# A change to a kernel

A Trainium2 kernel in raw Bass. Each change is traced through the code before it is run; then its result is given, and at the end why.

## The inputs

The reference program's inputs, by name, type and shape:

~~~text
L0_attn_a_hidden_states: float32 [16, 1024, 256]
L0_attn_a_Wq: float32 [256, 256]
L0_attn_a_Wk: float32 [256, 256]
L0_attn_a_Wv: float32 [256, 256]
L0_attn_a_Wb: float32 [256, 4]
L0_attn_a_conv_q_w: float32 [256, 4]
L0_attn_a_conv_k_w: float32 [256, 4]
L0_attn_a_conv_v_w: float32 [256, 4]
L0_attn_a_local_w: float32 [256, 7]
L0_attn_a_mid_w: float32 [256, 25]
L0_attn_a_r_w1: float32 [312, 624]
L0_attn_a_r_b1: float32 [624]
L0_attn_a_r_w2: float32 [624, 16]
L0_attn_a_r_b2: float32 [16]
L0_attn_a_mix_w: float32 [4, 64]
L0_attn_a_onorm_w: float32 [64]
L0_attn_a_Wo: float32 [256, 256]
L0_attn_b_w_qkv: float32 [768, 256]
L0_attn_b_w_out: float32 [256, 256]
L0_ffn_slot_init: float32 [64, 256]
L0_ffn_slot_scale: float32 [64, 1]
L0_ffn_w1: float32 [128, 512]
L0_ffn_b1: float32 [128]
L0_ffn_w2: float32 [64, 128]
L0_ffn_b2: float32 [64]
L0_ffn_gru_wih: float32 [768, 256]
L0_ffn_gru_whh: float32 [768, 256]
L0_ffn_gru_bih: float32 [768]
L0_ffn_gru_bhh: float32 [768]
L0_ffn_wv: float32 [256, 256]
L0_ffn_bv: float32 [256]
L0_ffn_wo: float32 [256, 256]
L0_ffn_bo: float32 [256]
L0_ffn_tau: float32 [1]
~~~

## The kernel

This version passes the check below. Parts that the changes do not touch are left out, as marked.

~~~python
from collections import namedtuple
from contextlib import ExitStack
import numpy as np
import concourse.bass as bass
from concourse import mybir
ALU = mybir.AluOpType
ACT = mybir.ActivationFunctionType
AX = mybir.AxisListType
F32 = mybir.dt.float32
BF16 = mybir.dt.bfloat16
P = 128
SEQS, L, D = 16, 1024, 256
T = L // P
HALVES = D // P
BANK = 512
NB = L // BANK
H, DH = 4, 64
# ... lines 18 to 20 left out
MID_STEPS, LOCAL_STEPS = -(-MID // SHIFTS), -(-LOCAL // SHIFTS)
PAD = SHIFTS * (MID_STEPS - 1)
PATHS = 4
FEATS = 14 * H
HID = 2 * (D + FEATS)
HC = -(-HID // P)
HLAST = HID - (HC - 1) * P
# ... lines 28 to 34 left out
CHUNK = 32
BLOCKS = P // CHUNK
def chain_of(eng, sem):
    count = [0]
    def settle(ins):
        count[0] += 1
        ins.then_inc(sem, 1)
        eng.wait_ge(sem, count[0])
    return settle
def bc(ap, n):
    return ap.unsqueeze(len(ap.shape)).to_broadcast(list(ap.shape) + [n])
# ... lines 46 to 49 left out
def clear(nc, s):
    nums = [x.num for x in s]
    nc.sync.sem_clear(range(min(nums), max(nums) + 1))
    nc.all_engine_barrier()
def setup(nc, w, k, ps, s):
    with ExitStack() as tmp:
        def sb(name, shape, dt=F32):
            return tmp.enter_context(nc.sbuf_tensor(name, shape, dt))
# ... lines 58 to 119 left out
            def _(pool):
                nc.gpsimd.memset(mean64[:], 1.0 / SLOTS).then_inc(s.const, 1)
                nc.gpsimd.memset(k.mhalf[:], -0.5).then_inc(s.const, 1)
                nc.gpsimd.memset(k.xn[:, :, D:D + 1], 1.0).then_inc(s.const, 1)
# ... lines 124 to 189 left out
def layer_norm(nc, k, ps, s, x, load=None):
    with nc.Block() as block:
        if load is not None:
            @block.sync
            def _(sp):
                sp.dma_start(x[:], load).then_inc(s.x_in, 16)
        @block.vector
        def _(dve):
# ... lines 198 to 206 left out
            nc.vector.tensor_scalar(k.vare[:], k.mv[:, :, 1], EPS, None, ALU.add).then_inc(s.var, 1)
# ... lines 208 to 215 left out
        def _(pool):
            pool.wait_ge(s.var, 1)
            nc.gpsimd.tensor_tensor(k.rstd[:], k.vare[:], k.mhalf[:, 0:T], ALU.pow).then_inc(s.rstd, 1)
        @block.tensor
        def _(pe):
            for n in range(NB):
                for a in range(HALVES):
                    for i in range(BANK // P):
                        t = n * (BANK // P) + i
                        pe.wait_ge(s.xn, t + 1)
                        last = nc.tensor.transpose(ps[:, HALVES * n + a, i * P:(i + 1) * P],
                                                   k.xn[:, t, a * P:(a + 1) * P], k.ident[:])
                    last.then_inc(s.turned, 1)
        @block.scalar
        def _(act):
            for n in range(NB):
                act.wait_ge(s.turned, HALVES * n + 1)
                nc.scalar.activation(k.xnT[:, 0, n * BANK:(n + 1) * BANK], ps[:, HALVES * n, :], ACT.Copy)
    clear(nc, s)
def project_and_convolve(nc, k, m, rep, pre, vT, acc, ps, s):
    outs = [vT, m.kT, m.qT]
    sq = [x[:].rearrange("p t d -> p (t d)").rearrange("p (a l) -> p a l", a=HALVES) for x in (m.local_tm, m.mid_tm)]
    with nc.Block() as block:
        @block.gpsimd
        def _(pool):
            nc.gpsimd.memset(pre[:, :, :, 0:3], 0.0).then_inc(s.padded, 1)
            pool.wait_ge(s.padded, 1)
            nc.gpsimd.memset(rep[:, :, 0:PAD + SHIFTS - 1], 0.0).then_inc(s.padded, 1)
        @block.sync
        def _(sp):
            sp.wait_ge(s.padded, 2)
            sp.wait_ge(s.silu, HALVES)
            for sh in range(SHIFTS):
                for g in range(P // CG):
                    sp.dma_start(rep[CG * sh:CG * (sh + 1), g::P // CG, PAD + sh:PAD + L],
                                 vT[CG * g:CG * (g + 1), :, 0:L - sh]).then_inc(s.rep, 16)
            sp.wait_ge(s.rep, 16 * SHIFTS * (P // CG))
        @block.tensor
        def _(pe):
# ... lines 255 to 265 left out
            for t in range(T):
                for c in range(HALVES):
                    last = nc.tensor.matmul(ps[:, 4, t * H:(t + 1) * H], k.xnT[:, c, t * P:(t + 1) * P],
                                            k.wb[:, c, :], start=(t == 0 and c == 0), stop=(c == HALVES - 1),
                                            skip_group_check=True)
# ... lines 271 to 292 left out
        def _(act):
            def evacuate(i):
                for a in range(HALVES):
                    for n in range(NB):
# ... lines 297 to 300 left out
                        nc.scalar.activation(pre[:, i % 2, a, 3 + n * BANK:3 + (n + 1) * BANK], ps[:, u % 4, :],
                                             ACT.Copy).then_inc(s.pre, 1)
# ... lines 303 to 316 left out
            for u in range(T // 2):
                act.wait_ge(s.turned, u + 1)
                nc.scalar.activation(m.v_tm[:, 2 * u:2 * u + 2, :].rearrange("p t d -> p (t d)"), ps[:, u, :],
                                     ACT.Copy).then_inc(s.tm, 1)
# ... lines 321 to 355 left out
def long_convolutions(nc, k, m, rep, A, TT, bounce, ps, s):
    Xd = m.delta_tm
# ... lines 358 to 366 left out
    def rows(b):
# ... lines 368 to 370 left out
    with nc.Block() as block:
        @block.gpsimd
        def _(pool):
            nc.gpsimd.memset(X, 0.0).then_inc(s.zeroed, 1)
            pool.wait_ge(s.zeroed, 1)
            nc.gpsimd.memset(X.rearrange("p i j -> p (i j)")[:, 0:CHUNK * CHUNK:CHUNK + 1], 1.0).then_inc(s.zeroed, 1)
            pool.wait_ge(s.zeroed, 2)
            nc.gpsimd.memset(TT, 0.0).then_inc(s.zeroed, 1)
            pool.wait_ge(s.zeroed, 3)
            nc.gpsimd.memset(Xd[:], 0.0).then_inc(s.zeroed, 1)
            nc.gpsimd.tensor_tensor(m.rn[:], m.ss[:], k.mhalf[:].rearrange("p (i n) -> p i n", i=2),
                                    ALU.pow).then_inc(s.rnorm, 1)
        @block.sync
        def _(sp):
            sp.wait_ge(s.a, T)
            for b in range(BLOCKS):
                sp.dma_start(bounce[0, b].rearrange("g r c -> r g c"),
                             heads(A, P)[rows(b), :, rows(b)]).then_inc(s.blocks_out, 16)
# ... lines 389 to 395 left out
            sp.wait_ge(s.zeroed, 4)
# ... lines 397 to 405 left out
        def _(pe):
            for u in range(T // 2):
                if u >= 2:
                    pe.wait_ge(s.a, 2 * (u - 1))
                for j in range(2):
                    t = 2 * u + j
                    for h in range(H):
                        part = slice(DH * (h % 2), DH * (h % 2) + DH)
# ... lines 414 to 418 left out
            for u, (c, a, n) in enumerate(units):
                steps, base = ((MID_STEPS, 0), (LOCAL_STEPS, MID_STEPS))[c]
# ... lines 421 to 445 left out
        def _(act):
            for c, dst in enumerate((m.mid_tm, m.local_tm)):
                for u in range(4 * c, 4 * c + 4):
                    a, n = units[u][1:]
                    act.wait_ge(s.conv, u + 1)
                    nc.scalar.activation(out_cm(a, n * BANK, BANK), ps[:, u % 4, :].rearrange("p (r d) -> p r d", d=D),
                                         ACT.Copy).then_inc(s.evac, 1)
                if c:
                    act.wait_ge(s.inverse_out, 32)
                for v in range(T // 2):
                    act.wait_ge(s.turned, c * (T // 2) + v + 1)
                    nc.scalar.activation(dst[:, 2 * v:2 * v + 2, :].rearrange("p t d -> p (t d)"),
                                         ps[:, 4 + v, :], ACT.Copy).then_inc(s.tm, 1)
        @block.vector
        def _(dve):
            settle = chain_of(dve, s.dve)
            settle(nc.vector.reciprocal(m.negd[:], m.ss[:, 0, :]))
            settle(nc.vector.tensor_tensor(m.negd[:], m.negd[:], m.beta[:], ALU.mult))
            settle(nc.vector.tensor_scalar(m.negd[:], m.negd[:], -1.0, None, ALU.mult))
            for u in range(T // 2):
                dve.wait_ge(s.gram, u + 1)
                for odd in range(2):
                    nc.vector.tensor_tensor(
                        heads(A, P)[:, 2 * u * H + odd:(2 * u + 2) * H:2],
                        ps[:, 4 + 2 * (u % 2) + odd, :].rearrange("p (g n) -> p g n", n=P),
                        bc(m.negd[:, 2 * u * H + odd:(2 * u + 2) * H:2], P), ALU.mult).then_inc(s.a, 1)
            dve.wait_ge(s.zeroed, 2)
            dve.wait_ge(s.blocks, 16)
            for i in range(1, CHUNK):
                settle(nc.vector.tensor_tensor(product[:, 0:i, 0:i], block_a[:, i:i + 1, 0:i].to_broadcast([P, i, i]),
                                               X[:, 0:i, 0:i].rearrange("p j c -> p c j"), ALU.mult))
                last = nc.vector.tensor_reduce(X[:, i, 0:i], product[:, 0:i, 0:i], AX.X, ALU.add)
                if i < CHUNK - 1:
                    settle(last)
                else:
                    last.then_inc(s.inverse, 1)
            dve.wait_ge(s.inverse, 1)
            nc.vector.tensor_copy(XT, X.rearrange("p i j -> p j i")).then_inc(s.inverse, 1)
            dve.wait_ge(s.rnorm, 1)
            settle(nc.vector.tensor_tensor(m.e[:], m.rn[:, 0, :], m.beta[:], ALU.mult))
# ... lines 486 to 694 stand in the diff
        def sb(name, shape):
            return tmp.enter_context(nc.sbuf_tensor(name, shape, F32))
        cross = sb("ro_cross", [P, 2, T, D])
        square = sb("ro_square", [P, 1, T, D])
        F = sb("ro_f", [P, T, FEATS])
        var = sb("ro_var", [P, T, PATHS * H])
        FT = sb("ro_ft", [FEATS, L])
        h1T = sb("ro_h1", [P, HC, L])
        lg = sb("ro_lg", [P, T * H, PATHS])
        red = sb("ro_red", [P, T * H])
        paths = [m.local_tm, m.mid_tm, m.delta_tm, m.v_tm]
# ... lines 706 to 710 left out
        with nc.Block() as block:
            @block.gpsimd
            def _(pool):
                for n, (i, j) in enumerate(pairs):
                    if n >= 2:
                        pool.wait_ge(s.crossed, n - 1)
                    nc.gpsimd.tensor_tensor(cross[:, n % 2], paths[i][:], paths[j][:], ALU.mult).then_inc(s.cross, 1)
            @block.scalar
            def _(act):
# ... lines 720 to 724 left out
                for n in range(NB):
                    act.wait_ge(s.ft_ps, n + 1)
                    nc.scalar.activation(FT[:, n * BANK:(n + 1) * BANK], ps[0:FEATS, n, :], ACT.Copy).then_inc(s.ft, 1)
                for n in range(NB):
                    for c in range(HC):
                        u = n * HC + c
                        rows = P if c < HC - 1 else HLAST
                        act.wait_ge(s.h1_ps, u + 1)
                        nc.scalar.activation(h1T[0:rows, c, n * BANK:(n + 1) * BANK], ps[0:rows, 2 + u % 4, :], ACT.Silu,
                                             bias=k.rb1[0:rows, c:c + 1]).then_inc(s.h1, 1)
# ... lines 735 to 738 left out
            def _(dve):
# ... lines 740 to 768 left out
                nc.vector.tensor_tensor(lg[:], lg[:], bc(red[:], PATHS), ALU.subtract).then_inc(s.shifted, 1)
# ... lines 770 to 775 left out
            def _(pe):
# ... lines 777 to 781 left out
                for n in range(NB):
                    for c in range(HC):
                        u = n * HC + c
                        rows = P if c < HC - 1 else HLAST
# ... lines 786 to 796 left out
                for t in range(T):
                    for c in range(HC):
                        rows = P if c < HC - 1 else HLAST
                        last = nc.tensor.matmul(ps[:, 6, t * H * PATHS:(t + 1) * H * PATHS], h1T[0:rows, c, t * P:(t + 1) * P],
                                                k.rw2[0:rows, c, :], start=(t == 0 and c == 0), stop=(c == HC - 1),
                                                skip_group_check=True)
                last.then_inc(s.logits, 1)
    clear(nc, s)
def mix_and_project(nc, k, m, ps, s):
    with ExitStack() as tmp:
        def sb(name, shape):
            return tmp.enter_context(nc.sbuf_tensor(name, shape, F32))
        part = [sb(f"mi_part{i}", [P, T, D]) for i in range(PATHS)]
# ... lines 810 to 820 left out
        with nc.Block() as block:
            @block.gpsimd
            def _(pool):
                nc.gpsimd.tensor_tensor(by_head(part[2]), by_head(paths[2]), weight(2), ALU.mult).then_inc(s.part, 1)
                pool.wait_ge(s.mixed, 1)
                nc.gpsimd.tensor_tensor(weighted[:], mixed[:], k.mixw[:].unsqueeze(1).to_broadcast([P, T, D]),
                                        ALU.mult).then_inc(s.weighted, 1)
                pool.wait_ge(s.scale_in, 1)
                nc.gpsimd.tensor_tensor(ms[:, 3, :], ms[:, 2, :], k.mhalf[:, 0:T * H], ALU.pow).then_inc(s.scale, 1)
            @block.vector
            def _(dve):
# ... lines 832 to 837 left out
                dve.wait_ge(s.part, 1)
                nc.vector.tensor_tensor(mixed[:], part[0][:], part[2][:], ALU.add).then_inc(s.mixed, 1)
# ... lines 840 to 850 left out
                for u in range(T // 2):
                    rows = slice(2 * u * H, (2 * u + 2) * H)
# ... lines 853 to 862 left out
            def _(act):
                act.wait_ge(s.mixed, 1)
                nc.scalar.activation(flat(sq), flat(mixed), ACT.Square).then_inc(s.square, 1)
                act.wait_ge(s.weighted, 1)
                act.wait_ge(s.sq_free, 1)
                nc.scalar.activation(flat(sq), flat(weighted), ACT.Square).then_inc(s.square, 1)
                for n in range(NB):
                    act.wait_ge(s.turned, HALVES * n + 1)
                    nc.scalar.activation(oT[:, 0, n * BANK:(n + 1) * BANK], ps[:, HALVES * n, :], ACT.Copy).then_inc(s.ot0, 1)
            @block.tensor
            def _(pe):
# ... lines 874 to 881 left out
                for t in range(T):
# ... lines 883 to 885 left out
                    for a in range(HALVES):
                        last = nc.tensor.matmul(ps[:, 4 + t // 2, (t % 2) * D:(t % 2 + 1) * D], oT[:, a, t * P:(t + 1) * P],
                                                k.wo[:, a, :], start=(t % 2 == 0 and a == 0), stop=(a == HALVES - 1),
                                                skip_group_check=True)
# ... lines 890 to 892 left out
def slot_ffn(nc, k, ps, s, tag, store=None):
    with ExitStack() as tmp:
        def sb(name, shape):
            return tmp.enter_context(nc.sbuf_tensor(name, shape, F32))
# ... lines 897 to 911 left out
        with nc.Block() as block:
            @block.tensor
            def _(pe):
# ... lines 915 to 929 left out
                for n in range(NB):
# ... lines 931 to 933 left out
                    last.then_inc(s.at_ps, 1)
# ... lines 935 to 966 left out
            def _(act):
                for n in range(NB):
                    act.wait_ge(s.h_ps, n + 1)
                    nc.scalar.activation(hT[:, n * BANK:(n + 1) * BANK], ps[:, n, :], ACT.Gelu,
                                         bias=k.hbias[:, 0:1]).then_inc(s.h, 1)
                act.wait_ge(s.shifted, 1)
                nc.scalar.activation(alpha[:].rearrange("p t n -> p (t n)"), alpha[:].rearrange("p t n -> p (t n)"),
                                     ACT.Exp).then_inc(s.exp, 1)
                for n in range(NB):
                    act.wait_ge(s.at_ps, n + 1)
                    nc.scalar.activation(alphaT[:, n * BANK:(n + 1) * BANK], ps[0:SLOTS, 4 + n, :],
                                         ACT.Copy).then_inc(s.alphat, 1)
                act.wait_ge(s.rz_in, 1)
                nc.scalar.activation(rz[:], rz[:], ACT.Tanh, scale=0.5).then_inc(s.rz, 1)
                act.wait_ge(s.n_in, 1)
                nc.scalar.activation(new[:], new[:], ACT.Tanh).then_inc(s.n, 1)
            @block.vector
            def _(dve):
# ... lines 985 to 1025 left out
                for u in range(T // 2):
                    dve.wait_ge(s.out, u + 1)
                    xs = k.x1[:, 2 * u:2 * u + 2, :].rearrange("p t d -> p (t d)")
                    nc.vector.tensor_tensor(xs, xs, ps[:, u, :], ALU.add).then_inc(s.x_out, 1)
            if store is not None:
                @block.sync
                def _(sp):
                    sp.wait_ge(s.x_out, T // 2)
                    sp.dma_start(store, k.x1[:]).then_inc(s.stored, 16)
                    sp.wait_ge(s.stored, 16)
    clear(nc, s)
GH = 4
AG = AH // GH
NBUF = 3
# ... lines 1040 to 1046 left out
def softmax_attention(nc, k, ps, s, stacked):
    with ExitStack() as tmp:
        def sb(name, shape, dt=F32):
            return tmp.enter_context(nc.sbuf_tensor(name, shape, dt))
        qs = sb("sa_qs", [P, NBUF, GH, L], BF16)
        ks = sb("sa_ks", [P, NBUF, GH, L], BF16)
# ... lines 1053 to 1059 left out
        with ExitStack() as early:
# ... lines 1061 to 1073 left out
            def max_pe(pe, g, first, n):
# ... lines 1075 to 1079 left out
                for t, j, c in PIECES[first:first + n]:
                    bank = take(pe)
# ... lines 1082 to 1090 left out
            def max_dve(dve, g, first, n):
                for t, j, c in PIECES[first:first + n]:
                    bank = give(dve)
# ... lines 1094 to 1096 left out
            def turn_max_pe(pe, g):
                pe.wait_ge(s.nm, g + 1)
                for n in range(NB):
                    bank = take(pe)
# ... lines 1101 to 1104 left out
            def turn_max_dve(dve, settle, g):
# ... lines 1106 to 1111 left out
                for n in range(NB):
                    bank = give(dve)
# ... lines 1114 to 1140 left out
            def sums_pe(pe, g, st):
                n, kt = STEPS[st]
                off = max(0, kt * P - n * BANK)
                if kt == 0 and g * NB + n:
                    pe.wait_ge(s.o_out, g * NB + n)
# ... lines 1146 to 1152 left out
            def turn_sums_pe(pe, g, n):
                pe.wait_ge(s.o_out, g * NB + n + 1)
                bank = take(pe)
# ... lines 1156 to 1158 left out
            def sums_dve(dve, g, n):
                dve.wait_ge(s.sums, g * len(STEPS) + (n + 1) * (BANK // P) + n * (BANK // P))
                nc.vector.tensor_copy(osb[:], ps[:, 7, :]).then_inc(s.o_out, 1)
            def turn_sums_dve(dve, settle, g, n):
                bank = give(dve).rearrange("p (i j c) -> p i j c", i=BANK // P, j=GH)
# ... lines 1164 to 1170 left out
            with nc.Block() as block:
                @block.gpsimd
                def _(pool):
                    nc.gpsimd.memset(va[:, :, :, AD:AD + 1], 1.0).then_inc(s.const, 1)
                    pool.wait_ge(s.const, 1)
                    nc.gpsimd.memset(ks[NCOMB * AD:QROWS], 1.0).then_inc(s.const, 1)
                    pool.wait_ge(s.const, 2)
                    for u in range(2 * HALVES * NB):
                        i, a, n = u // (HALVES * NB), u // NB % HALVES, u % NB
                        cols = slice(n * BANK, (n + 1) * BANK)
                        pool.wait_ge(s.second, u + 1)
                        nc.gpsimd.tensor_tensor(parts[i][:, 2, a, cols], rest[:, u % 2, :], parts[i][:, 1, a, cols],
                                                ALU.subtract).then_inc(s.third, 1)
                @block.tensor
                def _(pe):
# ... lines 1186 to 1194 left out
                    for t in range(T):
                        for c in range(HALVES):
                            last = nc.tensor.matmul(ps[:, 4 + t // 2, (t % 2) * D:(t % 2 + 1) * D],
                                                    k.xnT[:, c, t * P:(t + 1) * P], k.wqkvT[:, c, 2 * D:3 * D],
                                                    start=(t % 2 == 0 and c == 0), stop=(c == HALVES - 1),
                                                    skip_group_check=True)
# ... lines 1201 to 1220 left out
                def _(act):
                    for u in range(2 * HALVES * NB):
# ... lines 1223 to 1225 left out
                        nc.scalar.activation(parts[i][:, 0, a, cols], ps[:, u % 4, :], ACT.Copy).then_inc(s.first, 1)
                        act.wait_ge(s.rest, u + 1)
                        nc.scalar.activation(parts[i][:, 1, a, cols], rest[:, u % 2, :], ACT.Copy).then_inc(s.second, 1)
                    for u in range(T // 2):
                        act.wait_ge(s.v_ps, u + 1)
                        nc.scalar.activation(va[:, 2 * u:2 * u + 2, :, 0:AD],
                                             ps[:, 4 + u, :].rearrange("p (t h d) -> p t h d", t=2, h=AH),
                                             ACT.Copy).then_inc(s.v_out, 1)
# ... lines 1234 to 1245 left out
                def _(dve):
                    settle = chain_of(dve, s.dve)
                    for u in range(2 * HALVES * NB):
                        i, a, n = u // (HALVES * NB), u // NB % HALVES, u % NB
                        dve.wait_ge(s.first, u + 1)
# ... lines 1251 to 1273 left out
                def _(sp):
# ... lines 1275 to 1283 left out
                    def rows(g):
# ... lines 1285 to 1298 left out
        with nc.Block() as block:
            @block.tensor
            def _(pe):
                for n in range(NB):
                    for a in range(HALVES):
                        for i in range(BANK // P):
                            last = nc.tensor.transpose(ps[:, HALVES * n + a, i * P:(i + 1) * P],
                                                       otm[:, n * (BANK // P) + i, a * P:(a + 1) * P], k.ident[:])
                        last.then_inc(s.turned, 1)
                for t in range(T):
# ... lines 1309 to 1311 left out
                    for a in range(HALVES):
                        last = nc.tensor.matmul(ps[:, 4 + t // 2, (t % 2) * D:(t % 2 + 1) * D], oT[:, a, t * P:(t + 1) * P],
                                                k.woutT[:, a, :], start=(t % 2 == 0 and a == 0), stop=(a == HALVES - 1),
                                                skip_group_check=True)
# ... lines 1316 to 1318 left out
            def _(act):
                for n in range(NB):
                    act.wait_ge(s.turned, HALVES * n + 1)
                    nc.scalar.activation(oT[:, 0, n * BANK:(n + 1) * BANK], ps[:, HALVES * n, :], ACT.Copy).then_inc(s.ot0, 1)
            @block.vector
            def _(dve):
                for n in range(NB):
                    dve.wait_ge(s.turned, HALVES * n + 2)
                    nc.vector.tensor_copy(oT[:, 1, n * BANK:(n + 1) * BANK], ps[:, HALVES * n + 1, :]).then_inc(s.ot1, 1)
                for u in range(T // 2):
                    dve.wait_ge(s.out, u + 1)
                    xs = k.x1[:, 2 * u:2 * u + 2, :].rearrange("p t d -> p (t d)")
                    nc.vector.tensor_tensor(xs, xs, ps[:, 4 + u, :], ALU.add)
        nc.sync.sem_clear(range(stacked[0].num, stacked[-1].num + 1))
        clear(nc, s)
LN_SEMS = "x_in dve var rstd xn turned"
SEMS = {
    "ln": LN_SEMS,
# ... lines 1337 to 1344 stand in the diff
          "values_ps values out x_out stored dve",
    "sa": "const first second third rest qk_ps v_ps v_out ring_ready ring_free nm m_parts m_rows scores exp sums o_out "
          "turned ot0 ot1 out dve",
}
def build(nc, w, y):
    with ExitStack() as ctx:
        def sb(name, shape, dt=F32):
            return ctx.enter_context(nc.sbuf_tensor(name, shape, dt))
        ps = ctx.enter_context(nc.psum_tensor("ps", [P, 8, BANK], F32))
        k = named(
            "Constants",
# ... lines 1356 to 1361 left out
            ident=sb("ident", [P, P]), identb=sb("identb", [P, 4 * P], BF16),
            incl=sb("incl", [P, P]),
# ... lines 1364 to 1374 left out
        stacked = [ctx.enter_context(nc.semaphore(f"sa_stacked{g}")) for g in range(AG)]
        x_view = w["x"].rearrange("b (t p) d -> b p t d", p=P)
        y_view = y.rearrange("b (t p) d -> b p t d", p=P)
        bounce = nc.dram_tensor("bounce", [3, BLOCKS, T * H, CHUNK, CHUNK], F32, kind="Internal").ap()
        setup(nc, w, k, ps, s["su"])
        with nc.Fori(0, SEQS) as b:
            with ExitStack() as first:
                def sf(name, shape):
                    return first.enter_context(nc.sbuf_tensor(name, shape, F32))
                m = named(
                    "DeltaTensors",
                    kT=sf("kT", [P, HALVES, L]), qT=sf("qT", [P, HALVES, L]),
                    v_tm=sf("v_tm", [P, T, D]), k_tm=sf("k_tm", [P, T, D]), ev=sf("ev", [P, T, D]),
                    beta=sf("beta", [P, T * H]), ss=sf("ss", [P, 2, T * H]),
                    rn=sf("rn", [P, 2, T * H]), negd=sf("negd", [P, T * H]), e=sf("e", [P, T * H]),
                    prob=sf("prob", [P, T * H, PATHS]),
                    local_tm=sf("local_tm", [P, T, D]), mid_tm=sf("mid_tm", [P, T, D]),
                    delta_tm=sf("delta_tm", [P, T, D]))
                layer_norm(nc, k, ps, s["ln"], k.x1, load=x_view[b])
                with ExitStack() as inner:
                    pre = inner.enter_context(nc.sbuf_tensor("pre", [P, 2, HALVES, 3 + L], F32))
                    TT = pre[:].rearrange("p i a l -> p (i a l)")[:, 0:T * H * P].rearrange("p (t n) -> p t n", t=T)
                    A = inner.enter_context(nc.sbuf_tensor("A", [P, T, H * P], F32))
                    va = A[:].rearrange("p t n -> p (t n)").rearrange("p (i a l) -> p i a l", i=2, a=HALVES)
# ... lines 1399 to 1406 stand in the diff
            slot_ffn(nc, k, ps, s["ff"], "ffa")
            layer_norm(nc, k, ps, s["ln"], k.x1)
            softmax_attention(nc, k, ps, s["sa"], stacked)
            layer_norm(nc, k, ps, s["ln"], k.x1)
            slot_ffn(nc, k, ps, s["ff"], "ffb", store=y_view[b])
def laid_out(inputs):
    def a(name):
        return np.asarray(inputs[name])
    def lags(w, taps, steps):
        padded = np.zeros((D, SHIFTS * steps), w.dtype)
        padded[:, :taps] = w[:, ::-1]
        return padded.reshape(GROUPS, CG, steps, SHIFTS).transpose(3, 1, 2, 0).reshape(P, steps * GROUPS)
    def rows(v, n):
# ... lines 1420 to 1422 left out
    out = {
# ... lines 1424 to 1427 left out
        "Wo": a(own + "Wo"), "onorm": np.tile(a(own + "onorm_w"), P // DH)[:, None],
        "mixw": rows(a(own + "mix_w"), P),
        "rw1": a(own + "r_w1"), "rb1": a(own + "r_b1"), "rw2": a(own + "r_w2"), "rb2": rows(a(own + "r_b2"), P),
        "ident": np.eye(P, dtype=np.float32),
        "identb": np.tile(np.eye(P, dtype=np.float32), (1, 4)),
        "incl": (j >= i).astype(np.float32),
        "causal": np.where(j > i, NEG, 0.0).astype(np.float32),
        "causalT": np.where(i > j, NEG, 0.0).astype(np.float32),
        "ones2": ((i // DH) == j[:, 0:2]).astype(np.float32),
        "tau": rows(a(ffn + "tau"), P), "slot_init": a(ffn + "slot_init"), "slot_scale": a(ffn + "slot_scale"),
# ... lines 1438 to 1455 left out
~~~

## The check

Each version is built for the chip and then run in the instruction-level simulator with its race detector on. The run must end, and the outputs must be finite and agree with the reference within bounds. A version can fail by a data race, a semaphore race, a deadlock, NaN or inf, wrong values, a read of memory that it has not written, or a refusal by the build. The simulator fills memory that was never written with NaN and refuses most reads of bytes that still belong to an earlier tile. The race detector takes semaphore waits and drains, with what follows from them, as order. Queue order serves between TensorE's matmuls and transposes, except in the row-tile case below; on another engine it does not order a compute instruction's write after an earlier compute instruction's read, whatever the distance. It also counts as data races, when nothing orders them, two engines on one PSUM bank and 32-partition quadrant, reads included; two matmuls from different row tiles of one tiling mode into one bank and quadrant; and two Pool instructions in which different Q7 cores both read or both write the same 16 partitions, the cores being counted from each operand's start partition. A wait on an engine's compute instruction covers its earlier compute instructions. Most reads of SBUF or PSUM bytes last written under another tensor's name are refused, padding included.

## Change 1, to the kernel above

~~~diff
--- before.py
+++ after.py
@@ -486,209 +486,196 @@
             nc.vector.tensor_tensor(m.ev[:].rearrange("p t (h d) -> p (t h) d", h=H),
                                     m.v_tm[:].rearrange("p t (h d) -> p (t h) d", h=H), bc(m.e[:], DH), ALU.mult)
     clear(nc, s)
-def invert_tiles(nc, k, m, A, TT, ps, s):
+def delta_rule(nc, k, m, A, TT, ps, s):
     Xd = m.delta_tm[:].rearrange("p t (h n) -> p (t h) n", n=2 * CHUNK)
-    C, HALF, HP = CHUNK, 2 * CHUNK, H * P
+    C, HALF = CHUNK, 2 * CHUNK
     B0, B1, B2, B3 = (slice(C * b, C * (b + 1)) for b in range(BLOCKS))
     TOP, LOW = slice(0, HALF), slice(HALF, P)
+    KSU, O, ST, KQ, AT_T, L5, L6 = 0, 1, 2, (3, 4), 5, 6, 7
     with ExitStack() as tmp:
         def sb(name, shape):
             return tmp.enter_context(nc.sbuf_tensor(name, shape, F32))
-        AT5 = sb("ib_at5", [P, 2, H, P])
-        AT6 = sb("ib_at6", [HALF, 4, H, HALF])
-        Z = sb("ib_z", [P, 2, H, P])
-        Y6 = sb("ib_y6", [P, 2, H, HALF])
+        AT5 = sb("dr_at5", [P, 2, H, P])
+        AT6 = sb("dr_at6", [HALF, 4, H, HALF])
+        Z = sb("dr_z", [P, 2, H, P])
+        Y6 = sb("dr_y6", [P, 2, H, HALF])
+        S = sb("dr_s", [P, HALVES, P])
+        r = sb("dr_r", [P, 2, D])
+        u = sb("dr_u", [P, 2, D])
+        attnT = sb("dr_attn", [P, 2, H * P])
         def tile(ap, t):
             return ap[:, t, :].rearrange("p (h n) -> p h n", h=H)
-        def bank(b, n):
-            return ps[:, b, 0:H * n].rearrange("p (h n) -> p h n", h=H)
-        def y5(t):
-            return ps[:, 2 + t % 2, 0:H * C].rearrange("p (h n) -> p h n", h=H)
-        def x10(t):
-            return ps[:, 2 + t % 2, H * C:2 * H * C].rearrange("p (h n) -> p h n", h=H)
-        def t01(t):
-            return ps[:, 2 + t % 2, 2 * H * C:4 * H * C].rearrange("p (h n) -> p h n", h=H)
-        stages = [(step, step - 1, step - 2, step - 3, step - 4) for step in range(T + 4)]
+        def bank(b, n, first=0):
+            return ps[:, b, first:first + H * n].rearrange("p (h n) -> p h n", h=H)
+        y5, x10, t01 = bank(L5, C), bank(L5, C, H * C), bank(L5, HALF, 2 * H * C)
+        at, y6, t6 = bank(AT_T, P), bank(L6, HALF), bank(AT_T, HALF)
+        steps = [(step, step - 1, step - 2, step - 3, step - 4, step - 5) for step in range(T + 5)]
         with nc.Block() as block:
             @block.gpsimd
             def _(pool):
                 nc.gpsimd.memset(AT5[:], 0.0).then_inc(s.zeroed, 1)
                 nc.gpsimd.memset(Z[:], 0.0).then_inc(s.zeroed, 1)
+                nc.gpsimd.memset(S[:], 0.0).then_inc(s.zeroed, 1)
             @block.tensor
             def _(pe):
-                for t0, t1, t2, t3, t4 in stages:
-                    if 0 <= t0 < T:
-                        if t0 >= 2:
-                            pe.wait_ge(s.at5, 2 * (t0 - 1))
-                            pe.wait_ge(s.at6, t0 - 1)
+                for t0, t1, t2, t3, t4, t in steps:
+                    if t >= 0:
+                        b = t % 2
+                        if t:
+                            pe.wait_ge(s.attn, 2 * t)
                         for h in range(H):
-                            last = nc.tensor.transpose(bank(t0 % 2, P)[:, h], tile(A, t0)[:, h], k.ident[:])
+                            rows = slice(DH * (h % 2), DH * (h % 2) + DH)
+                            last = nc.tensor.matmul(ps[:, KQ[h % 2], h * P:(h + 1) * P], m.kT[rows, h // 2, t * P:(t + 1) * P],
+                                                    m.qT[rows, h // 2, t * P:(t + 1) * P],
+                                                    start=(h < 2), stop=True, skip_group_check=True)
+                        last.then_inc(s.kq, 1)
+                        if t:
+                            pe.wait_ge(s.state, 2 * t)
+                        for a in range(HALVES):
+                            last = nc.tensor.matmul(ps[:, KSU, a * P:(a + 1) * P], m.kT[:, a, t * P:(t + 1) * P], S[:, a, :],
+                                                    start=(a == 0), stop=True, skip_group_check=True)
+                        last.then_inc(s.ks, 1)
+                    if t0 < T:
+                        if t4 > 0:
+                            pe.wait_ge(s.t6, t4)
+                        elif t0 > 0:
+                            pe.wait_ge(s.at6, t0)
+                        for h in range(H):
+                            last = nc.tensor.transpose(at[:, h], tile(A, t0)[:, h], k.ident[:])
                         last.then_inc(s.at_ps, 1)
+                    if t >= 0:
+                        if t:
+                            pe.wait_ge(s.o_out, t)
+                        for a in range(HALVES):
+                            nc.tensor.matmul(ps[:, O, a * P:(a + 1) * P], m.qT[:, a, t * P:(t + 1) * P], S[:, a, :],
+                                             start=(a == 0), stop=False, skip_group_check=True)
                     if 0 <= t1 < T:
                         pe.wait_ge(s.at5, 2 * (t1 + 1))
-                        if t1 >= 2:
-                            pe.wait_ge(s.x10, t1 - 1)
-                            pe.wait_ge(s.t01, t1 - 1)
-                            pe.wait_ge(s.t23, t1 - 1)
+                        if t1:
+                            pe.wait_ge(s.z, 2 * t1)
+                        if t2 > 0:
+                            pe.wait_ge(s.x10, t2)
+                            pe.wait_ge(s.t01, t2)
+                            pe.wait_ge(s.t23, t2)
                         for h in range(H):
-                            last = nc.tensor.matmul(y5(t1)[:, h], AT5[:, t1 % 2, h, :], Xd[:, t1 * H + h, 0:C],
+                            last = nc.tensor.matmul(y5[:, h], AT5[:, t1 % 2, h, :], Xd[:, t1 * H + h, 0:C],
                                                     start=(h == 0), stop=True, skip_group_check=True)
                         last.then_inc(s.y5_ps, 1)
+                    if t >= 0:
+                        pe.wait_ge(s.r, t + 1)
+                        for h in range(H):
+                            last = nc.tensor.matmul(ps[:, KSU, D + h * DH:D + (h + 1) * DH], TT[:, t, h * P:(h + 1) * P],
+                                                    r[:, b, h * DH:(h + 1) * DH], start=False, stop=True,
+                                                    skip_group_check=True)
+                        last.then_inc(s.u_ps, 1)
                     if 0 <= t2 < T:
-                        pe.wait_ge(s.z, 2 * (t2 + 1))
+                        pe.wait_ge(s.z, 2 * min(t1 + 1, T))
                         for h in range(H):
-                            nc.tensor.matmul(x10(t2)[:, h], tile(TT, t2)[:, h], Z[:, t2 % 2, h, 0:C],
+                            nc.tensor.matmul(x10[:, h], tile(TT, t2)[:, h], Z[:, t2 % 2, h, 0:C],
                                              start=(h == 0), stop=True, skip_group_check=True)
                         for h in range(H):
-                            last = nc.tensor.matmul(t01(t2)[:, h], Z[:, t2 % 2, h, :],
+                            last = nc.tensor.matmul(t01[:, h], Z[:, t2 % 2, h, :],
                                                     tile(TT, t2)[:, h].rearrange("p (b n) -> p b n", n=C)[:, 1::2],
                                                     start=False, stop=True, skip_group_check=True)
                         last.then_inc(s.x_ps, 1)
+                    if t >= 0:
+                        pe.wait_ge(s.u, t + 1)
+                        if t < T - 1:
+                            for a in range(HALVES):
+                                last = nc.tensor.matmul(ps[:, ST, a * P:(a + 1) * P], m.k_tm[:, t, a * P:(a + 1) * P],
+                                                        u[:, b, a * P:(a + 1) * P], start=(t == 0 and a == 0), stop=False,
+                                                        skip_group_check=True)
+                            last.then_inc(s.s_ps, 1)
+                        pe.wait_ge(s.attn, 2 * (t + 1))
+                        for h in range(H):
+                            last = nc.tensor.matmul(ps[:, O, h * DH:(h + 1) * DH], attnT[:, b, h * P:(h + 1) * P],
+                                                    u[:, b, h * DH:(h + 1) * DH], start=False, stop=True,
+                                                    skip_group_check=True)
+                        last.then_inc(s.o, 1)
                     if 0 <= t3 < T:
                         pe.wait_ge(s.x10, t3 + 1)
                         pe.wait_ge(s.at6, t3 + 1)
-                        if t3 >= 2:
-                            pe.wait_ge(s.y6, t3 - 1)
+                        if t3:
+                            pe.wait_ge(s.y6, t3)
                         for h in range(H):
-                            last = nc.tensor.matmul(bank(4 + t3 % 2, HALF)[LOW, h], AT6[:, t3 % 4, h, :],
-                                                    Xd[TOP, t3 * H + h, :], start=(h == 0), stop=True,
-                                                    skip_group_check=True)
+                            last = nc.tensor.matmul(y6[LOW, h], AT6[:, t3 % 4, h, :], Xd[TOP, t3 * H + h, :],
+                                                    start=(h == 0), stop=True, skip_group_check=True)
                         last.then_inc(s.y6_ps, 1)
                     if 0 <= t4 < T:
                         pe.wait_ge(s.y6, t4 + 1)
                         pe.wait_ge(s.t23, t4 + 1)
-                        if t4 >= 2:
-                            pe.wait_ge(s.t6, t4 - 1)
+                        pe.wait_ge(s.at6, min(t0 + 1, T))
+                        if t4:
+                            pe.wait_ge(s.t6, t4)
                         for h in range(H):
-                            last = nc.tensor.matmul(bank(6 + t4 % 2, HALF)[TOP, h], Y6[LOW, t4 % 2, h, :],
-                                                    tile(TT, t4)[LOW, h, HALF:P], start=(h == 0), stop=True,
-                                                    skip_group_check=True)
+                            last = nc.tensor.matmul(t6[TOP, h], Y6[LOW, t4 % 2, h, :], tile(TT, t4)[LOW, h, HALF:P],
+                                                    start=(h == 0), stop=True, skip_group_check=True)
                         last.then_inc(s.t_ps, 1)
             @block.vector
             def _(dve):
-                dve.wait_ge(s.zeroed, 2)
-                for t0, t1, t2, t3, t4 in stages:
-                    if 0 <= t0 < T:
+                settle = chain_of(dve, s.dve)
+                dve.wait_ge(s.zeroed, 3)
+                for t0, t1, t2, t3, t4, t in steps:
+                    b = t % 2
+                    if t >= 0:
+                        dve.wait_ge(s.ks, t + 1)
+                        settle(nc.vector.tensor_tensor(r[:, b, :].rearrange("p (h d) -> p h d", h=H),
+                                                       ps[:, KSU, 0:D].rearrange("p (h d) -> p h d", h=H),
+                                                       bc(m.negd[:, t * H:(t + 1) * H], DH), ALU.mult))
+                        nc.vector.tensor_tensor(r[:, b, :], r[:, b, :], m.ev[:, t, :], ALU.add).then_inc(s.r, 1)
+                        for odd in range(2):
+                            nc.vector.tensor_tensor(attnT[:, b, :].rearrange("p (h n) -> p h n", h=H)[:, odd::2],
+                                                    ps[:, KQ[odd], :].rearrange("p (h n) -> p h n", h=H)[:, odd::2],
+                                                    k.incl[:].unsqueeze(1).to_broadcast([P, H // 2, P]), ALU.mult)\
+                                .then_inc(s.attn, 1)
+                    if t0 < T:
                         dve.wait_ge(s.at_ps, t0 + 1)
                         if t0 >= 2:
                             dve.wait_ge(s.y5_ps, t0 - 1)
-                        nc.vector.tensor_copy(AT5[B0, t0 % 2, :, B1], bank(t0 % 2, P)[B0, :, B1]).then_inc(s.at5, 1)
-                        nc.vector.tensor_copy(AT5[B2, t0 % 2, :, B3], bank(t0 % 2, P)[B2, :, B3]).then_inc(s.at5, 1)
+                        nc.vector.tensor_copy(AT5[B0, t0 % 2, :, B1], at[B0, :, B1]).then_inc(s.at5, 1)
+                        nc.vector.tensor_copy(AT5[B2, t0 % 2, :, B3], at[B2, :, B3]).then_inc(s.at5, 1)
                         if t0 >= 4:
                             dve.wait_ge(s.y6_ps, t0 - 3)
-                        nc.vector.tensor_copy(AT6[:, t0 % 4], bank(t0 % 2, P)[TOP, :, HALF:P]).then_inc(s.at6, 1)
+                        nc.vector.tensor_copy(AT6[:, t0 % 4], at[TOP, :, HALF:P]).then_inc(s.at6, 1)
                     if 0 <= t2 < T:
                         dve.wait_ge(s.x_ps, t2 + 1)
-                        nc.vector.tensor_copy(Xd[B1, t2 * H:(t2 + 1) * H, 0:C], x10(t2)[B1]).then_inc(s.x10, 1)
-                        nc.vector.tensor_copy(tile(TT, t2)[B0, :, B1], t01(t2)[B0, :, 0:C]).then_inc(s.t01, 1)
+                        nc.vector.tensor_copy(Xd[B1, t2 * H:(t2 + 1) * H, 0:C], x10[B1]).then_inc(s.x10, 1)
+                        nc.vector.tensor_copy(tile(TT, t2)[B0, :, B1], t01[B0, :, 0:C]).then_inc(s.t01, 1)
+                    if t >= 0:
+                        if t < T - 1:
+                            dve.wait_ge(s.s_ps, t + 1)
+                            for part in (TOP, LOW):
+                                nc.vector.tensor_copy(S[part, :, part],
+                                                      ps[part, ST, 0:D].rearrange("p (a n) -> p a n", a=2)[:, :, part])\
+                                    .then_inc(s.state, 1)
+                        dve.wait_ge(s.o, t + 1)
+                        nc.vector.tensor_tensor(m.delta_tm[:, t, :].rearrange("p (h d) -> p h d", h=H),
+                                                ps[:, O, 0:D].rearrange("p (h d) -> p h d", h=H),
+                                                bc(m.rn[:, 1, t * H:(t + 1) * H], DH), ALU.mult).then_inc(s.o_out, 1)
             @block.scalar
             def _(act):
                 act.wait_ge(s.zeroed, 2)
-                for t0, t1, t2, t3, t4 in stages:
+                for t0, t1, t2, t3, t4, t in steps:
                     if 0 <= t1 < T:
                         act.wait_ge(s.y5_ps, t1 + 1)
                         if t1 >= 2:
                             act.wait_ge(s.x_ps, t1 - 1)
-                        nc.scalar.activation(Z[B1, t1 % 2, :, B0], y5(t1)[B1], ACT.Copy).then_inc(s.z, 1)
-                        nc.scalar.activation(Z[B3, t1 % 2, :, B2], y5(t1)[B3], ACT.Copy).then_inc(s.z, 1)
+                        nc.scalar.activation(Z[B1, t1 % 2, :, B0], y5[B1], ACT.Copy).then_inc(s.z, 1)
+                        nc.scalar.activation(Z[B3, t1 % 2, :, B2], y5[B3], ACT.Copy).then_inc(s.z, 1)
+                    if t >= 0:
+                        act.wait_ge(s.u_ps, t + 1)
+                        nc.scalar.activation(u[:, t % 2, :], ps[:, KSU, D:2 * D], ACT.Copy).then_inc(s.u, 1)
                     if 0 <= t2 < T:
                         act.wait_ge(s.x_ps, t2 + 1)
-                        nc.scalar.activation(tile(TT, t2)[B2, :, B3], t01(t2)[B2, :, C:HALF], ACT.Copy).then_inc(s.t23, 1)
+                        nc.scalar.activation(tile(TT, t2)[B2, :, B3], t01[B2, :, C:HALF], ACT.Copy).then_inc(s.t23, 1)
                     if 0 <= t3 < T:
                         act.wait_ge(s.y6_ps, t3 + 1)
                         if t3 >= 2:
                             act.wait_ge(s.t_ps, t3 - 1)
-                        nc.scalar.activation(Y6[LOW, t3 % 2], bank(4 + t3 % 2, HALF)[LOW], ACT.Copy).then_inc(s.y6, 1)
+                        nc.scalar.activation(Y6[LOW, t3 % 2], y6[LOW], ACT.Copy).then_inc(s.y6, 1)
                     if 0 <= t4 < T:
                         act.wait_ge(s.t_ps, t4 + 1)
-                        nc.scalar.activation(tile(TT, t4)[TOP, :, HALF:P], bank(6 + t4 % 2, HALF)[TOP],
-                                             ACT.Copy).then_inc(s.t6, 1)
-    clear(nc, s)
-def recurrence(nc, k, m, TT, ps, s):
-    with ExitStack() as tmp:
-        S = tmp.enter_context(nc.sbuf_tensor("re_s", [P, HALVES, P], F32))
-        r = tmp.enter_context(nc.sbuf_tensor("re_r", [P, 2, D], F32))
-        u = tmp.enter_context(nc.sbuf_tensor("re_u", [P, 2, D], F32))
-        attnT = tmp.enter_context(nc.sbuf_tensor("re_attn", [P, 2, H * P], F32))
-        KS, U, O, ST, KQ = 0, 2, 4, 6, (7, 3)
-        with nc.Block() as block:
-            @block.gpsimd
-            def _(pool):
-                nc.gpsimd.memset(S[:], 0.0).then_inc(s.zeroed, 1)
-            @block.tensor
-            def _(pe):
-                pe.wait_ge(s.zeroed, 1)
-                for t in range(T):
-                    b = t % 2
-                    if t:
-                        pe.wait_ge(s.attn, 2 * t)
-                    for h in range(H):
-                        rows = slice(DH * (h % 2), DH * (h % 2) + DH)
-                        last = nc.tensor.matmul(ps[:, KQ[h % 2], h * P:(h + 1) * P], m.kT[rows, h // 2, t * P:(t + 1) * P],
-                                                m.qT[rows, h // 2, t * P:(t + 1) * P],
-                                                start=(h < 2), stop=True, skip_group_check=True)
-                    last.then_inc(s.kq, 1)
-                    if t:
-                        pe.wait_ge(s.state, 2 * t)
-                    for a in range(HALVES):
-                        last = nc.tensor.matmul(ps[:, KS + b, a * P:(a + 1) * P], m.kT[:, a, t * P:(t + 1) * P], S[:, a, :],
-                                                start=(a == 0), stop=True, skip_group_check=True)
-                    last.then_inc(s.ks, 1)
-                    if t >= 2:
-                        pe.wait_ge(s.o_out, t - 1)
-                    for a in range(HALVES):
-                        nc.tensor.matmul(ps[:, O + b, a * P:(a + 1) * P], m.qT[:, a, t * P:(t + 1) * P], S[:, a, :],
-                                         start=(a == 0), stop=False, skip_group_check=True)
-                    pe.wait_ge(s.r, t + 1)
-                    for h in range(H):
-                        last = nc.tensor.matmul(ps[:, U, h * DH:(h + 1) * DH], TT[:, t, h * P:(h + 1) * P],
-                                                r[:, b, h * DH:(h + 1) * DH], start=(h == 0), stop=True,
-                                                skip_group_check=True)
-                    last.then_inc(s.u_ps, 1)
-                    pe.wait_ge(s.u, t + 1)
-                    if t < T - 1:
-                        for a in range(HALVES):
-                            last = nc.tensor.matmul(ps[:, ST, a * P:(a + 1) * P], m.k_tm[:, t, a * P:(a + 1) * P],
-                                                    u[:, b, a * P:(a + 1) * P], start=(t == 0 and a == 0), stop=False,
-                                                    skip_group_check=True)
-                        last.then_inc(s.s_ps, 1)
-                    pe.wait_ge(s.attn, 2 * (t + 1))
-                    for h in range(H):
-                        last = nc.tensor.matmul(ps[:, O + b, h * DH:(h + 1) * DH], attnT[:, b, h * P:(h + 1) * P],
-                                                u[:, b, h * DH:(h + 1) * DH], start=False, stop=True,
-                                                skip_group_check=True)
-                    last.then_inc(s.o, 1)
-            @block.vector
-            def _(dve):
-                settle = chain_of(dve, s.dve)
-                for t in range(T):
-                    b = t % 2
-                    dve.wait_ge(s.ks, t + 1)
-                    settle(nc.vector.tensor_tensor(r[:, b, :].rearrange("p (h d) -> p h d", h=H),
-                                                   ps[:, KS + b, 0:D].rearrange("p (h d) -> p h d", h=H),
-                                                   bc(m.negd[:, t * H:(t + 1) * H], DH), ALU.mult))
-                    nc.vector.tensor_tensor(r[:, b, :], r[:, b, :], m.ev[:, t, :], ALU.add).then_inc(s.r, 1)
-                    dve.wait_ge(s.kq, t + 1)
-                    for odd in range(2):
-                        nc.vector.tensor_tensor(attnT[:, b, :].rearrange("p (h n) -> p h n", h=H)[:, odd::2],
-                                                ps[:, KQ[odd], :].rearrange("p (h n) -> p h n", h=H)[:, odd::2],
-                                                k.incl[:].unsqueeze(1).to_broadcast([P, H // 2, P]), ALU.mult)\
-                            .then_inc(s.attn, 1)
-                    if t < T - 1:
-                        dve.wait_ge(s.s_ps, t + 1)
-                        nc.vector.tensor_copy(S[0:DH, :, 0:DH], ps[0:DH, ST, 0:D].rearrange("p (a n) -> p a n", a=2)[:, :, 0:DH])\
-                            .then_inc(s.state, 1)
-                        nc.vector.tensor_copy(S[DH:P, :, DH:P], ps[DH:P, ST, 0:D].rearrange("p (a n) -> p a n", a=2)[:, :, DH:P])\
-                            .then_inc(s.state, 1)
-                    dve.wait_ge(s.o, t + 1)
-                    nc.vector.tensor_tensor(m.delta_tm[:, t, :].rearrange("p (h d) -> p h d", h=H),
-                                            ps[:, O + b, 0:D].rearrange("p (h d) -> p h d", h=H),
-                                            bc(m.rn[:, 1, t * H:(t + 1) * H], DH), ALU.mult).then_inc(s.o_out, 1)
-            @block.scalar
-            def _(act):
-                for t in range(T):
-                    act.wait_ge(s.u_ps, t + 1)
-                    nc.scalar.activation(u[:, t % 2, :], ps[:, U, 0:D], ACT.Copy).then_inc(s.u, 1)
+                        nc.scalar.activation(tile(TT, t4)[TOP, :, HALF:P], t6[TOP], ACT.Copy).then_inc(s.t6, 1)
     clear(nc, s)
 def route(nc, k, m, ps, s):
     with ExitStack() as tmp:
@@ -1337,8 +1324,7 @@
     "su": "loaded all_in const dve prepared hs pe back",
     "pc": "padded proj pre conv silu beta tanh turned tm squared sums rep dve",
     "lc": "conv evac turned tm gram a zeroed rnorm blocks_out blocks inverse inverse_out inverse_in dve",
-    "ib": "zeroed at_ps at5 at6 y5_ps z x_ps x10 t01 t23 y6_ps y6 t_ps t6",
-    "re": "zeroed kq attn ks r u_ps u s_ps state o o_out dve",
+    "dr": "zeroed at_ps at5 at6 y5_ps z x_ps x10 t01 t23 y6_ps y6 t_ps t6 kq attn ks r u_ps u s_ps state o o_out dve",
     "ro": "cross crossed square squared feats ft_ps ft h1_ps h1 logits shifted exp dve",
     "mi": "part mixed weighted scale_in scale square sq_free normed turned ot0 ot1 out dve",
     "ff": "h_ps h logits shifted exp alpha gathered at_ps alphat gi git_ps git gates rz_in rz n_in n mem memt_ps memt "
@@ -1399,8 +1385,7 @@
                     with nc.sbuf_tensor("rep", [P, GROUPS, PAD + L], F32) as rep:
                         project_and_convolve(nc, k, m, rep, pre, va[:, 0], va[:, 1], ps, s["pc"])
                         long_convolutions(nc, k, m, rep, A, TT, bounce, ps, s["lc"])
-                    invert_tiles(nc, k, m, A, TT, ps, s["ib"])
-                    recurrence(nc, k, m, TT, ps, s["re"])
+                    delta_rule(nc, k, m, A, TT, ps, s["dr"])
                 route(nc, k, m, ps, s["ro"])
                 mix_and_project(nc, k, m, ps, s["mi"])
             layer_norm(nc, k, ps, s["ln"], k.x1)
~~~

### Trace

1. Hunks.
- Hunk 1: `invert_tiles` and `recurrence` merge into `delta_rule`. SBUF: AT5, AT6, Z, Y6, S, r, u, attnT under new names. Banks: KSU=0 (ks in columns 0:256, u in 256:512), O=1, ST=2, KQ=3,4, AT_T=5 (`at` and `t6`), L5=6 (y5 0:128, x10 128:256, t01 256:512), L6=7. Steps 0..12, t0=step, t1=step-1, …, t=step-5. `pe.wait_ge(s.zeroed, 1)` and `dve.wait_ge(s.kq, t + 1)` are gone.
- Hunk 2: sets "ib" and "re" become "dr", which holds every name used.
- Hunk 3: one call replaces two.

2. The range of t. `steps` runs over `range(T + 5)`, so step=0..12 and t=-5..7. The guard `t >= 0` gives t=0..7, and `t0 < T` gives 0..7. All indices are in range.

3. Dropped `s.kq` wait. DVE waits `s.ks >= t+1`; the ks matmuls follow the kq matmuls on PE. The check lets a wait on an engine's compute instruction cover its earlier compute instructions, so the reads of banks 3 and 4 are ordered. The next kq write waits `s.attn >= 2t`.

4. Zeroed S. PE first reads S at step 5. PE waited `s.at5 >= 2` at step 1, and DVE incremented it after `dve.wait_ge(s.zeroed, 3)`. That chain closes it. The three Pool memsets have no waits between them. Each covers 128 partitions from partition 0, so each core writes its own 16 partitions. ACT waits `s.zeroed >= 2` for Z, the second increment of one in-order engine, with S's memset after it.

5. Bank 5, transposes. Does step t0's transpose overwrite data still being read?
- Step 0: no wait.
- Steps 1..4 (t4 ≤ 0): `s.at6 >= t0` covers all DVE reads of the previous `at`.
- Step 5 (t4=1): `s.t6 >= 1`, which is ACT's read of t6 for t4=0, issued at step 4. That t6 matmul waited `s.at6 >= min(5, 8) = 5`, covering DVE's step-4 reads.
- Step 7: `s.t6 >= 3`, the same pattern.

The t6 write at step 11 (t4=7) waits `s.t6 >= 7` and `s.at6 >= 8`. ACT's t6 read follows `t_ps`, which follows the DVE reads of that step. DVE's next reads follow `at_ps`, which follows ACT's read. The t6 matmul uses rows LOW while the neighbouring transposes use full rows, and a semaphore chain separates them on both sides.

6. Bank 6, PE writes.
- The y5 write at t1 waits `s.z >= 2*t1`, covering ACT's earlier y5 reads. For t2>0 it waits x10, t01, t23 ≥ t2, which are the reads for index t2-1 in the previous step.
- Step 2 (t1=1, t2=0): no earlier x reads exist.
- The x10/t01 write waits `s.z >= 2*min(t1+1, T)`. Step 2 needs 4, the two y5 reads of that step.
- Step 9: t1=8, so there is no y5 block, and t2=7. The x10 write waits only `s.z >= 16`, already met at step 8. The reads for t2=6 from step 8 need other cover.
 - DVE x10/t01 (index 6): step 9 has t=4. PE waited `s.state >= 8` and `s.r >= 5`, and r for t=4 is a later DVE instruction than step 8's t01 copy. Covered.
 - ACT t23 (index 6): at step 9, PE waits `s.r` and no `s.u` before the x10 write. At step 8, PE's t4=4 block waited `s.y6 >= 5` and `s.t23 >= 5`, and `s.t6 >= 4`. y6 ≥ 5 is index 4, from step 7; t6 ≥ 4 is index 3, from step 7. Neither reaches step 8's t23 (count 7).

7. The open question from step 6: is ACT's step-8 read `t01[B2, :, C:HALF]` (t2=6, raising `s.t23` to 7) ordered before PE's step-9 write of x10/t01 (t2=7)? ACT's step-8 order is z(7), u(3), t23(6), y6(5), t6(4). PE needs a wait on t23(6) or later.

PE's waits after step 8's x matmuls:
- Step 8: `s.u >= 4` (u(3), before t23(6)); `s.attn >= 8`; `s.x10 >= 6`; `s.at6 >= 6`; `s.y6 >= 5` for t3=5 (y6(4), step 7); then the t4 block of step 6.
- Step 9: `s.attn >= 8`; `s.state >= 8`; `t0 < T` is false, so no `s.t6` wait; `s.o_out >= 4`; the t1 block is skipped, and with it `pe.wait_ge(s.t23, t2)`; `s.r >= 5`; `s.z >= 16` (z(7), before t23(6)).

Through DVE: it waits only on zeroed, its own chain and PE counters (ks, at_ps, y5_ps, y6_ps, x_ps, s_ps, o), and those carry only what PE had waited on. The latest ACT point known to PE is u(3). PE then writes `t01[:, h]` on all 128 partitions of bank 6, columns 256:512, over the bytes ACT reads in quadrant 2. This is an unordered write after read. The Trainium skill, "PSUM — Partial Sum Buffer", states that two engines on one bank and quadrant collide. The old code alternated banks 2 and 3, so index 7 landed away from index 6.

8. The same check at step 8 (t1=7, t2=6): the y5 block waits `s.t23 >= 6`, so the gap exists only at step 9.

9. Bank 6, readers. After `x_ps`, DVE reads quadrants B1 and B0 and ACT reads B2, which are disjoint. ACT's y5 reads (B1, B3) precede that step's x write and follow the previous DVE reads through the y5 waits.

10. Bank 0.
- The ks write for t waits `s.state >= 2t`; state follows `s_ps`, which follows `s.u >= t`, so ACT's u read is covered.
- The u write waits `s.r >= t+1`, after DVE's ks read.
- `start=False` on columns 256:512: ks with `a == 0` started the bank on all quadrants, so the bits are clear and the matmul overwrites.

11. Banks 1, 2 and 7.
- O waits `s.o_out >= t`.
- ST accumulates after the `s.state >= 2t` wait.
- y6 waits `s.y6 >= t3`.
- x10's `start=(h == 0)` clears bits only, after y5 has been read.

12. SBUF hazards.
- TT tile t is read by the u matmul at step t+5. ACT's t6(t) must precede it. Steps 5..7: the transpose wait `s.t6 >= t4 = t+1` covers it.
- Step 8 (t=3): t0=8, so that wait is skipped. The last t6 wait was step 7's `s.t6 >= 3` (indices 0..2). t6(3) is ACT's last instruction of step 7. Before the u matmul, step 8 waits `s.z >= 14`, which is z(6), ACT's first work of step 7, plus `s.t23 >= 6` (t23(5), step 7, before t6(3)), at5, state, o_out and r.
- z(7) is not waited until the x block, after the u matmul. DVE's r(3) depends on `s.ks`, with no later ACT point.
- So PE's read of `TT[:, 3, ...]` is unordered with ACT's write `tile(TT, 3)[TOP, :, HALF:P]`. This is a read-after-write race, one step earlier than the finding in step 7. It recurs at steps 9..12: step 9 knows only t6 ≥ 4 and needs 5.
- `delta_tm[:, t]` overwrites Xd tile t after `s.o`, later on PE than the y6 read at step t+3.

13. Deadlock. Each PE wait names work of the same or an earlier step whose own waits PE has already raised; at6 at step 4 needs `y6_ps >= 1`, from step 3. No cycle appears.

14. Space. The buffers add 16+16 KiB-scale tensors: 4096+4096+4096+2048+1024+2048+2048+4096 = 23,552 B per partition. They are allocated after `rep` is freed; the total cannot be formed from the printed lines.

15. Weighing. Steps 0..7 close on explicit waits. At step 8 the skipped `t0 < T` block removes the only `s.t6` wait guarding the TT read. At step 9 the skipped t1 block leaves bank 6 unguarded. Both orderings are missing on every schedule, in the first sequence. The forecast is a data race, met first on TT tile 3 between ScalarE's write and TensorE's read.

Verdict before the run: it fails with a data race (chance of passing: 3 in 100).

### Result

The version failed with a data race.

~~~text
RaceCondition: Single-core race (core 0)
READ(pre) without proper synchronization with prior op WRITE(pre) which is Activation instruction #81, but this READ is only synchronized with Activation instructions through #79.
Prior Instruction I-1799 : ACT Activation wait:S[dr_t_ps]>=4 out=[dt.float32@pre_set+1600:[[4108, 64], [128, 4], [1, 64]]] in=[dt.float32@ps_set+2560:[[4096, 64], [1, 256]], 0, 1, 0] func=ActivationFunctionType.Copy  update:S[dr_t6]++1
Current Instruction I-1401 :  PE Matmult wait:S[dr_r]>=4 out=[dt.float32@ps_set+256:[[4096, 128], [1, 64]]] in=[dt.float32@dr_r_set+256:[[512, 128], [1, 64]], dt.float32@pre_set+1536:[[4108, 128], [1, 128]]] start_tensor_calc=False stop_tensor_calc=True tile_size=(128, 128) tile_position=(0, 0) 
~~~

## Trying a fix

Step 12 found it: I-1799 is ScalarE's `t6` copy for tile 3 (#81); I-1401, waiting `dr_r >= 4`, reads that tile, while TensorE knows Activation through #79. The repair needs `s.t6 >= t + 1` there and, for step 7's bank 6 gap, `s.t23 >= t2`.

~~~diff
--- before.py
+++ after.py
@@ -564,4 +564,5 @@
                     if t >= 0:
                         pe.wait_ge(s.r, t + 1)
+                        pe.wait_ge(s.t6, t + 1)
                         for h in range(H):
                             last = nc.tensor.matmul(ps[:, KSU, D + h * DH:D + (h + 1) * DH], TT[:, t, h * P:(h + 1) * P],
@@ -571,4 +572,6 @@
                     if 0 <= t2 < T:
                         pe.wait_ge(s.z, 2 * min(t1 + 1, T))
+                        if t2:
+                            pe.wait_ge(s.t23, t2)
                         for h in range(H):
                             nc.tensor.matmul(x10[:, h], tile(TT, t2)[:, h], Z[:, t2 % 2, h, 0:C],
~~~

Each `u` matmul now follows the last write of its TT tile, and the step 9 write of bank 6 follows ScalarE's `t23` read. Both counts come from the step before, whose TensorE work is already issued, so no cycle arises. Later increments of `s.t6` and `s.t23` need matmuls issued after the waits. No buffer is added. The remaining risk is a fault that the early stop hid, such as another tail hazard. Chance of passing: 90 in 100.

The patched version passed the check.

The run confirms that the patched order closes the reported race and that no other fault shows, on the simulator and not on a chip. The `s.t6` wait cures both faults. "The repair needs ... `s.t23 >= t2`" overstates: at step 9 `s.t6 >= 5` already covers the step 8 `t01` read, so the second hunk adds no order. The merge is kept whole, and only the `u` matmul waits more.

## Why change 1 failed

The rule that decides the case is that a read on one engine needs a wait that covers its producer on another, at every step. The Trainium skill, "Trainium Architecture — The Big Picture", says that engines synchronize only through semaphores.

In the kernel before the change, `clear`, with its `all_engine_barrier`, stood between `invert_tiles` and `recurrence` and protected these reads. A chip is exposed too (not run): the matmul could read a stale block.

The trace in hindsight. Step 12 decided it: the skipped `t0 < T` wait at step 8 and the pair on TT tile 3 both match the message. Step 15 ranked it correctly ahead of the bank 6 fault from step 7, which is real by the code, though not reported.

Step 14 has one loose phrase, "16+16 KiB-scale tensors": there are eight tensors of at most 4096 B per partition, and the sum 23,552 B is right. It left the total open because of left-out lines; the run of the patched version settles that the buffers fit. The recurrence at steps 9..12 holds on recount (not run).

To carry over. When two phases separated by a barrier are merged into one skewed loop, list each buffer the later phase reads from the earlier one and find the wait on its producer at every step. Check the tail steps in particular, where a guard such as `t0 < T` drops a wait that covered it only by accident.
